# Attention pipeline reordered: relu placement, one-step sparsemax thresholds with immediate settling, and embeddings emptied by the scalar engine into an SBUF buffer

A Trainium2 kernel in raw Bass, reviewed for correctness before it was run.

## The reference

~~~python
import numpy as np
import jax
import jax.numpy as jnp
def _softmax(x, axis=-1):
    return jax.nn.softmax(x, axis=axis)
def _gelu(x):
    return jax.nn.gelu(x, approximate=True)
def _silu(x):
    return jax.nn.silu(x)
def _sigmoid(x):
    return jax.nn.sigmoid(x)
def _layernorm(x, axis=-1, eps=1e-05):
    m = jnp.mean(x, axis=axis, keepdims=True)
    v = jnp.var(x, axis=axis, keepdims=True)
    return (x - m) / jnp.sqrt(v + eps)
def _scatter_add(tgt, idx, src, axis=0):
    return tgt.at[idx].add(src)
def _segment_sum(src, seg, n):
    return jax.ops.segment_sum(src, seg, n)
kernel_name = 'mk_audio_tower_d1_tok_audfeat512_r4_236433'
def setup_inputs(seed: int=0):
    np.random.seed(seed)
    _w = jnp.asarray
    def _rec_inputs():
        import jax
        import jax.numpy as jnp
        _rk = jax.random.key(seed)
        x = -0.0003702 + 0.999946 * jax.random.normal(jax.random.fold_in(_rk, 1), (16, 64, 750), jnp.float32)
        return x
    x = _rec_inputs()
    def _L0_tok_setup():
        import jax, jax.numpy as jnp
        import numpy as np
        PATCH_SIZE = 200
        EMBED_DIM = 128
        IN_FEATURES = 2 * (PATCH_SIZE // 2 + 1)
        HIDDEN = 4 * IN_FEATURES
        key = jax.random.key(seed)
        k_x, k_w1, k_b1, k_w2, k_b2 = jax.random.split(key, 5)
        scale1 = 1.0 / np.sqrt(IN_FEATURES)
        scale2 = 1.0 / np.sqrt(HIDDEN)
        return {'x': jax.random.normal(k_x, (64, 64, 1000), dtype=jnp.float32), 'w1': jax.random.normal(k_w1, (IN_FEATURES, HIDDEN), dtype=jnp.float32) * scale1, 'b1': jax.random.normal(k_b1, (HIDDEN,), dtype=jnp.float32) * scale1, 'w2': jax.random.normal(k_w2, (HIDDEN, EMBED_DIM), dtype=jnp.float32) * scale2, 'b2': jax.random.normal(k_b2, (EMBED_DIM,), dtype=jnp.float32) * scale2}
    _L0_tok_all = _L0_tok_setup()
    _L0_tok_in = {k: v for k, v in _L0_tok_all.items() if k in ('w1', 'b1', 'w2', 'b2')}
    del _L0_tok_all
    def _L0_attn_setup():
        import jax, jax.numpy as jnp
        import numpy as np
        HEADS = 8
        DIM_HEAD = 64
        SCALE = DIM_HEAD ** (-0.5)
        DIM = 128
        INNER = HEADS * DIM_HEAD
        def sparsemax(z):
            n = z.shape[-1]
            z_sorted = jnp.flip(jnp.sort(z, axis=-1), axis=-1)
            cssv = jnp.cumsum(z_sorted, axis=-1)
            r = jnp.arange(1, n + 1, dtype=z.dtype)
            support = 1.0 + r * z_sorted > cssv
            k = jnp.sum(support, axis=-1, keepdims=True)
            tau = (jnp.take_along_axis(cssv, k - 1, axis=-1) - 1.0) / k.astype(z.dtype)
            return jnp.maximum(z - tau, 0.0)
        key = jax.random.key(seed)
        k1, k2, k3, k4 = jax.random.split(key, 4)
        B, N = (2, 512)
        x = jax.random.normal(k1, (B, N, DIM), dtype=jnp.float32)
        W_qkv = jax.random.normal(k2, (DIM, 3 * INNER), dtype=jnp.float32) * DIM ** (-0.5)
        W_out = jax.random.normal(k3, (INNER, DIM), dtype=jnp.float32) * INNER ** (-0.5)
        b_out = jax.random.normal(k4, (DIM,), dtype=jnp.float32) * 0.02
        return {'x': x, 'W_qkv': W_qkv, 'W_out': W_out, 'b_out': b_out}
    _L0_attn_all = _L0_attn_setup()
    _L0_attn_in = {k: v for k, v in _L0_attn_all.items() if k in ('W_qkv', 'W_out', 'b_out')}
    del _L0_attn_all
    def _L0_ffn_setup():
        import jax, jax.numpy as jnp
        import numpy as np
        B, T, D = (4, 2048, 128)
        E, F, CAP = (8, 512, 1024)
        key = jax.random.key(seed)
        ks = jax.random.split(key, 6)
        s = 0.02
        return {'x': jax.random.normal(ks[0], (B, T, D), dtype=jnp.float32), 'Wr': jax.random.normal(ks[1], (D, E), dtype=jnp.float32) * s, 'W1': jax.random.normal(ks[2], (E, D, F), dtype=jnp.float32) * s, 'b1': jax.random.normal(ks[3], (E, F), dtype=jnp.float32) * s, 'W2': jax.random.normal(ks[4], (E, F, D), dtype=jnp.float32) * s, 'b2': jax.random.normal(ks[5], (E, D), dtype=jnp.float32) * s}
    _L0_ffn_all = _L0_ffn_setup()
    _L0_ffn_in = {k: v for k, v in _L0_ffn_all.items() if k in ('Wr', 'W1', 'b1', 'W2', 'b2')}
    del _L0_ffn_all
    return {'x': x, 'L0_tok_w1': _L0_tok_in['w1'], 'L0_tok_b1': _L0_tok_in['b1'], 'L0_tok_w2': _L0_tok_in['w2'], 'L0_tok_b2': _L0_tok_in['b2'], 'L0_attn_W_qkv': _L0_attn_in['W_qkv'], 'L0_attn_W_out': _L0_attn_in['W_out'], 'L0_attn_b_out': _L0_attn_in['b_out'], 'L0_ffn_Wr': _L0_ffn_in['Wr'], 'L0_ffn_W1': _L0_ffn_in['W1'], 'L0_ffn_b1': _L0_ffn_in['b1'], 'L0_ffn_W2': _L0_ffn_in['W2'], 'L0_ffn_b2': _L0_ffn_in['b2']}
def reference(x, L0_tok_w1, L0_tok_b1, L0_tok_w2, L0_tok_b2, L0_attn_W_qkv, L0_attn_W_out, L0_attn_b_out, L0_ffn_Wr, L0_ffn_W1, L0_ffn_b1, L0_ffn_W2, L0_ffn_b2):
    import jax
    import jax.numpy as jnp
    def _L0_tok_ref(x, w1, b1, w2, b2):
        import jax, jax.numpy as jnp
        import numpy as np
        PATCH_SIZE = 200
        EMBED_DIM = 128
        IN_FEATURES = 2 * (PATCH_SIZE // 2 + 1)
        HIDDEN = 4 * IN_FEATURES
        B, C, T = x.shape
        P = PATCH_SIZE
        pad = -T % P
        if pad:
            x = jnp.pad(x, ((0, 0), (0, 0), (0, pad)))
            T = T + pad
        S = T // P
        xp = x.reshape(B, C, S, P)
        fr = jnp.fft.rfft(xp, axis=-1)
        feats = jnp.concatenate([jnp.abs(fr), jnp.angle(fr)], axis=-1)
        h = jax.nn.gelu(feats @ w1 + b1, approximate=False)
        out = h @ w2 + b2
        return out.reshape(B, C * S, EMBED_DIM)
    def _L0_attn_ref(x, W_qkv, W_out, b_out):
        import jax, jax.numpy as jnp
        import numpy as np
        HEADS = 8
        DIM_HEAD = 64
        SCALE = DIM_HEAD ** (-0.5)
        DIM = 128
        INNER = HEADS * DIM_HEAD
        def sparsemax(z):
            n = z.shape[-1]
            z_sorted = jnp.flip(jnp.sort(z, axis=-1), axis=-1)
            cssv = jnp.cumsum(z_sorted, axis=-1)
            r = jnp.arange(1, n + 1, dtype=z.dtype)
            support = 1.0 + r * z_sorted > cssv
            k = jnp.sum(support, axis=-1, keepdims=True)
            tau = (jnp.take_along_axis(cssv, k - 1, axis=-1) - 1.0) / k.astype(z.dtype)
            return jnp.maximum(z - tau, 0.0)
        B, N, _ = x.shape
        qkv = x @ W_qkv
        q, k, v = jnp.split(qkv, 3, axis=-1)
        def to_heads(t):
            return t.reshape(B, N, HEADS, DIM_HEAD).transpose(0, 2, 1, 3)
        q, k, v = (to_heads(q), to_heads(k), to_heads(v))
        sim = jnp.einsum('bhid,bhjd->bhij', q, k) * SCALE
        attn = sparsemax(sim)
        out = jnp.einsum('bhij,bhjd->bhid', attn, v)
        out = out.transpose(0, 2, 1, 3).reshape(B, N, INNER)
        return out @ W_out + b_out
    def _L0_ffn_ref(x, Wr, W1, b1, W2, b2):
        import jax, jax.numpy as jnp
        import numpy as np
        B, T, D = (4, 2048, 128)
        E, F, CAP = (8, 512, 1024)
        Bb, Tt, Dd = x.shape
        N = Bb * Tt
        C = min(CAP, N)
        x_flat = x.reshape(N, Dd)
        logits = x_flat @ Wr
        probs = jax.nn.softmax(logits, axis=0)
        vals, idx = jax.lax.top_k(probs.T, C)
        selected = x_flat[idx]
        h = jax.nn.gelu(jnp.einsum('ecd,edf->ecf', selected, W1) + b1[:, None, :], approximate=False)
        out_e = jnp.einsum('ecf,efd->ecd', h, W2) + b2[:, None, :]
        weighted = vals[..., None] * out_e
        output = jnp.zeros_like(x_flat).at[idx.reshape(-1)].add(weighted.reshape(-1, Dd))
        return output.reshape(Bb, Tt, Dd)
    h = _L0_tok_ref(x, L0_tok_w1, L0_tok_b1, L0_tok_w2, L0_tok_b2)
    h = h + _L0_attn_ref(_layernorm(h, axis=-1), L0_attn_W_qkv, L0_attn_W_out, L0_attn_b_out)
    h = h + _L0_ffn_ref(_layernorm(h, axis=-1), L0_ffn_Wr, L0_ffn_W1, L0_ffn_b1, L0_ffn_W2, L0_ffn_b2)
    return h
_drawn_inputs = setup_inputs
def setup_inputs(seed=0):
    import zlib
    import numpy as np
    out = dict(_drawn_inputs(seed))
    spreads = {}
    factors = {'L0_tok_b1': 6.599,
     'L0_tok_b2': 8.0,
     'L0_attn_b_out': 8.0,
     'L0_ffn_Wr': 64.0,
     'L0_ffn_W1': 64.0,
     'L0_ffn_b1': 64.0,
     'L0_ffn_W2': 64.0,
     'L0_ffn_b2': 64.0}
    for name, (base, spread) in spreads.items():
        noise = np.random.default_rng([zlib.crc32(name.encode()), seed]).standard_normal(out[name].shape)
        drawn = base * np.exp(spread * noise) if base else spread * noise
        out[name] = jnp.asarray(drawn.astype(out[name].dtype))
    for name, factor in factors.items():
        out[name] = (out[name] * factor).astype(out[name].dtype)
    return out
~~~

## The kernel before

This version passed the check below.

Parts that the change does not touch are left out, as marked.

~~~python
import math
from contextlib import ExitStack
import numpy as np
import concourse.bass as bass
from concourse import mybir
ds = bass.ds
class Tally:
    def __init__(self, sem):
        self.sem, self.base, self.k = sem, 0, 0
    def up(self, n=1):
        self.k += n
        return self.base + self.k
    def now(self):
        return self.base + self.k
    def enter(self, i, start, per):
        self.start, self.per, self.outer = start, per, self.base + self.k
        self.base, self.k = self.outer + (i - start) * per, 0
    def leave(self, trips):
        assert self.k == self.per, (self.k, self.per)
        self.base, self.k = self.outer + trips * self.per, 0
class Counts:
    def __init__(self, sems):
        self.t = {n: Tally(s) for n, s in sems.items()}
    def up(self, name, n=1):
        return self.t[name].up(n)
    def job(self, s):
        return s, self.t[f"slot{s}"].up()
    def enter(self, i, start, per):
        self.loop = per
        for n, k in per.items():
            self.t[n].enter(i, start, k)
    def leave(self, trips):
        for n in self.loop:
            self.t[n].leave(trips)
PLAN = [("turn", 0), ("turn", 1), ("out", 1), ("score", 4), ("mix", 0), ("score", 5), ("mix", 1), ("relu", 2),
        ("emb", 0), ("relu", 3),
        ("turn", 2), ("turn", 3), ("score", 6), ("mix", 2), ("score", 7), ("mix", 3), ("col2", 0), ("col1", 0),
        ("qk", 0), ("relu", 4), ("qk", 1), ("qk", 2), ("relu", 5), ("qk", 3), ("v", 0), ("v", 1),
        ("turn", 4), ("turn", 5), ("next", 0), ("mix", 4), ("next", 1), ("mix", 5), ("logit", 0), ("out", 0),
        ("hid", 0), ("relu", 6), ("hid", 1), ("relu", 7),
        ("turn", 6), ("turn", 7), ("next", 2), ("mix", 6), ("next", 3), ("mix", 7),
        ("hid", 2), ("relu next", 0), ("hid", 3), ("relu next", 1)]
NO_JOB = ("mix", "relu", "relu next")
BEFORE = ("emb", "col1", "qk", "v", "next", "relu next")
AFTER = (("out", 1), ("col2", 0), ("logit", 0))
START = [("first", 0), ("first", 1), ("first", 2), ("first", 3), ("emb", 0), ("col1", 0), ("qk", 0), ("qk", 1),
         ("qk", 2), ("qk", 3), ("next", 0), ("next", 1), ("v", 0), ("v", 1), ("next", 2), ("next", 3),
         ("hid", 0), ("hid", 1), ("relu next", 0), ("hid", 2), ("relu next", 1), ("hid", 3)]
END = [("out", 1), ("col2", 0), ("logit", 0)]
def walk(c, plan, skip=()):
    at = 0
    for kind, n in plan:
        job = None
        if kind not in NO_JOB:
            if kind not in skip and (kind, n) not in skip:
                job = c.job(at % 3)
            at += 1
        elif kind == "mix" and n % 4 == 0:
            c.heads = c.job(3)
        if kind not in skip and (kind, n) not in skip:
            yield kind, n, job
def per_round(rounds):
    n = {f"slot{s}": 0 for s in range(4)}
    at = 0
    for kind, k in PLAN:
        if kind not in NO_JOB:
            n[f"slot{at % 3}"] += rounds
            at += 1
        elif kind == "mix" and k % 4 == 0:
            n["slot3"] += rounds
    return n
def audio_tower(nc, x, tok_w1, tok_b1, tok_w2, tok_b2, w_qkv, w_out, b_out, w_r, e_w1, e_b1, e_w2, e_b2,
                cos_c, sin_c, out):
    f32, bf16, i32 = mybir.dt.float32, mybir.dt.bfloat16, mybir.dt.int32
    ALU, ACT, AX = mybir.AluOpType, mybir.ActivationFunctionType, mybir.AxisListType
    RMAX, RADD = bass.bass_isa.ReduceOp.max, bass.bass_isa.ReduceOp.add
    P = 128
    B, CH, T = x.shape
    PATCH = 200
    S = -(-T // PATCH)
    BINS = PATCH // 2 + 1
    HALF = PATCH // 2
    HID = tok_w1.shape[1]
    D = tok_w2.shape[1]
    MT = 7
    MW = -(-HID // MT)
    MS = [min(MW, HID - MW * m) for m in range(MT)]
    ROWS = B * CH
    XT = ROWS // P
    NTOK = ROWS * S
    NT = NTOK // P
    G = NTOK // 512
    SEQ = NTOK // B
    HEADS, DH = 8, 64
    INNER = HEADS * DH
    E = w_r.shape[1]
    F = e_w1.shape[2]
    CAP = min(1024, NTOK)
    CT = CAP // P
    EPS = 1e-5
    TINY = 1e-36
    SIGN, PI_BITS = -2147483648, 0x40490FDB
    LOWEST = -3.0e38
    rows2 = nc.dram_tensor("rows2", (NTOK, D), f32, kind="Internal").ap()
    ctx = ExitStack()
    with ctx:
        def sb(name, shape, dt=f32):
            return ctx.enter_context(nc.sbuf_tensor(name, shape, dt))
# ... lines 109 to 150 left out
        w2t = sb("w2t", [MW, MT, D])
        b2b = sb("b2b", [P, D])
        bob = sb("bob", [P, D])
        wqkv = sb("wqkv", [P, 3 * INNER])
        wo = sb("wo", [P, INNER // P, D])
        wr = sb("wr", [P, E])
        h = sb("h", [P, NT, D])
        hid = sb("hid", [MW, MT, 512])
        stats = sb("stats", [P, 4, 6])
        mv = sb("mv", [P, 4, 2])
        var_eps = sb("var_eps", [P, 4])
        rstd = sb("rstd", [P, 4])
        zero = sb("zero", [P, 1])
        minus_half = sb("minus_half", [P, 4])
        xn = sb("xn", [P, 4, D])
        xn2 = sb("xn2", [P, 4, D])
        cut = front()
        qk = [cut([P, 8, 512]) for i in range(2)]
        v_sb = [cut([P, 4, INNER]) for i in range(2)]
        NS = 4
        sc = [cut([P, 4, SEQ]) for i in range(NS)]
        prob = [cut([P, 4, SEQ]) for i in range(NS)]
        prob_t = [cut([P, 4, SEQ]) for i in range(2)]
        o_t = cut([P, 4, SEQ])
        cut = back()
        cut([P, 2 * NTOK])
        sc2 = cut([P, 8, SEQ])
        x2_t = cut([P, 512])
        xcur = sb("xcur", [P, 512])
        top = sb("top", [P, 8, 16])
        csum = sb("csum", [P, 8, 16])
        cand = sb("cand", [P, 8, 16])
        tau = sb("tau", [P, 2, 8])
        minus_tau = sb("minus_tau", [P, 2, 8])
        above = sb("above", [P, 8])
        more = sb("more", [P, 2, 3])
        more_all = sb("more_all", [P, 2, 3], i32)
        seg16 = sb("seg16", [P, 8, 16])
        inv16 = sb("inv16", [P, 8, 16])
        r_sum = sb("r_sum", [P, 4])
        r_cnt = sb("r_cnt", [P, 4])
        go_w = sb("go_w", [P, 32])
        go_t = sb("go_t", [P, 32])
        go_4 = sb("go_4", [P, 4])
        go = sb("go", [P, 1], i32)
        ident = sb("ident", [P, P])
        lg = sb("lg", [P, E, NT])
        c8 = [sb(f"c8_{i}", [P, E]) for i in range(8)]
        BITS = 30
        thr = sb("thr", [P, E], i32)
# ... lines 201 to 246 left out
        ps = [ctx.enter_context(nc.psum_tensor(f"ps{i}", [P, 1024], f32)) for i in range(4)]
        names = ["slot0", "slot1", "slot2", "slot3",
# ... lines 249 to 251 left out
                 "mag_ok", "den_ok", "ratio_ok", "atan_ok", "feat_ok", "ve_ok", "rstd_ok", "xn_ok",
                 "xn2_ok", "relu_ok", "tau_ok", "more_ok", "pool_held", "held", "anymore_ok", "rows_out",
                 "mx_in", "mx_ok", "ex_in", "ex_ok", "sm_in", "sm_ok", "cnt_in", "rk_in", "hot_ok",
                 "slots_ok", "ew_in0", "ew_in1", "xg_in0", "xg_in1", "xg_used", "y_ok", "y_out", "y_free", "ew_used"]
        sems = {n: None if n.startswith("slot") and n[4:].isdigit() else ctx.enter_context(nc.semaphore(n))
                for n in names}
        block = ctx.enter_context(nc.Block())
        def layernorm(v, c, tiles, to):
            v.drain()
            for j in range(4):
                v.bn_stats(stats[:, j, :], tiles[:, j, :])
            v.drain()
            for j in range(4):
                v.bn_aggr(mv[:, j, :], stats[:, j, :])
            v.drain()
            v.tensor_scalar(var_eps[:, :], mv[:, :, 1], EPS, None, ALU.add).then_inc(sems["ve_ok"], 1)
            v.wait_ge(sems["rstd_ok"], c.up("rstd_ok"))
            for j in range(4):
                last = v.tensor_scalar(to[:, j, :], tiles[:, j, :], mv[:, j, 0:1], rstd[:, j:j + 1],
                                       ALU.subtract, ALU.mult)
            return last
        @block.sync
        def _(sp):
            c = Counts(sems)
            for n in ("free0", "free1", "free2", "free3", "fold_used", "ratio_ok", "rows_out"):
                sp.sem_inc(sems[n], 1)
            xr = x.rearrange("b c t -> (b c) t")
            with sp.Fori(0, NTOK // 1024) as i:
# ... lines 280 to 304 left out
        def _(g):
# ... lines 306 to 327 left out
            def anymore(d):
                g.wait_ge(sems["more_ok"], c.up("more_ok"))
                g.sem_inc(sems["pool_held"], 1)
                g.partition_all_reduce(more_all[:, d % 2, :], more[:, d % 2, :], P, RMAX)\
                    .then_inc(sems["anymore_ok"], 1)
            def attention_round(first=False, last=False):
                if not first:
                    power()
# ... lines 336 to 354 left out
            anymore(1)
            attention_round(first=True)
            with g.Fori(0, G // 2 - 2) as r:
                c.enter(r, 0, {"ve_ok": 4, "more_ok": 8})
# ... lines 359 to 371 left out
            def gather(e, p):
                g.wait_ge(sems["slots_ok"], e + 1)
                g.wait_ge(sems["xg_used"], e + 1)
                g.sem_inc(sems["pool_held"], 1)
                for s in range(CT):
                    g.indirect_dma_start(xg[p][:, s, :], None, rows2[:, :],
                                         bass.IndirectOffsetOnAxis(ap=gather_at[p][:, s:s + 1], axis=0))\
                        .then_inc(sems[f"xg_in{p}"], 16)
            def scatter(e, p, first=False):
                g.wait_ge(sems["y_ok"], e + 1)
                if not first:
                    g.wait_ge(sems["y_out"], e * (16 * CT))
                g.sem_inc(sems["y_free"], 1)
                for s in range(CT):
                    g.indirect_dma_start(orow[:, :], bass.IndirectOffsetOnAxis(ap=add_at[p][:, s:s + 1], axis=0),
                                         y[p][:, s, :], None, compute_op=ALU.add)\
                        .then_inc(sems["y_out"], 16)
            g.sem_inc(sems["y_free"], 1)
            gather(0, 0)
            gather(1, 1)
            gather(2, 0)
            scatter(0, 0, first=True)
            with g.Fori(0, (E - 4) // 2) as n:
                for p in range(2):
# ... lines 396 to 402 left out
        def _(a):
# ... lines 404 to 408 left out
            for m in range(MT):
                a.dma_start(w2t[0:MS[m], m, :], tok_w2[m * MW:m * MW + MS[m], :]).then_inc(sems["tok_w_in"], 16)
                a.dma_start(b1c[0:MS[m], m:m + 1], tok_b1[m * MW:m * MW + MS[m]].rearrange("(p a) -> p a", a=1))\
                    .then_inc(sems["tok_w_in"], 16)
            a.dma_start(b2b[:, :], tok_b2.partition_broadcast(P)).then_inc(sems["tok_w_in"], 16)
            a.dma_start(bob[:, :], b_out.partition_broadcast(P)).then_inc(sems["tok_w_in"], 16)
            a.dma_start(wqkv[:, :], w_qkv).then_inc(sems["att_w_in"], 16)
            a.dma_start(wo[:, :, :], w_out.rearrange("(k p) d -> p k d", p=P)).then_inc(sems["att_w_in"], 16)
            a.dma_start(wr[:, :], w_r).then_inc(sems["att_w_in"], 16)
            def filled(job):
                a.wait_ge(sems[f"full{job[0]}"], job[1])
            def empty(job, dst, cols, func=ACT.Copy, **kw):
                filled(job)
                s = job[0]
                a.activation(dst, ps[s][:, 0:cols], func, **kw).then_inc(sems[f"free{s}"], 1)
            with a.Fori(0, NTOK // 1024) as i:
                c.enter(i, 0, {f"slot{s}": 1 for s in range(4)} | {"msq_ok": 1})
                jobs = [c.job(s) for s in range(4)]
                for s, (k, dst) in enumerate(((BINS, even_t), (HALF - 1, odd_t))):
                    filled(jobs[s])
                    for t in range(2):
                        last = a.activation(
                            dst[:, t * 512:(t + 1) * 512].rearrange("k (r s) -> k s r", s=S),
                            ps[s][0:k, t * 512:(t + 1) * 512].rearrange("k (s r) -> k s r", s=S), ACT.Copy)
                    last.then_inc(sems[f"free{s}"], 1)
                filled(jobs[2])
                a.wait_ge(sems["ratio_ok"], i + 1)
                a.activation(re[:, :], ps[2][0:BINS, :], ACT.Copy).then_inc(sems["free2"], 1)
                a.drain().then_inc(sems["re_ok"], 1)
                a.wait_ge(sems["msq_ok"], c.up("msq_ok"))
                a.activation(f_mag[:, ds(i * 1024, 1024)], mag_sq[:, :], ACT.Sqrt).then_inc(sems["mag_ok"], 1)
                c.leave(NTOK // 1024)
            a.wait_ge(sems["ratio_ok"], NTOK // 1024 + 1)
            with a.Fori(0, G) as t:
                a.activation(f_ang[:, ds(t * 512, 512)], f_ang[:, ds(t * 512, 512)], ACT.Arctan)\
                    .then_inc(sems["atan_ok"], 1)
            a.wait_ge(sems["tok_w_in"], 16 * (6 + 2 * MT))
            def attention_round(t, p, plan=PLAN, skip=()):
                for kind, n, job in walk(c, plan, skip):
                    if kind in ("first", "hid"):
                        filled(job)
                        for m in range(2 * n, min(2 * n + 2, MT)):
                            last = a.activation(hid[0:MS[m], m, :], ps[job[0]][0:MS[m], m % 2 * 512:(m % 2 + 1) * 512],
                                                ACT.Gelu, bias=b1c[0:MS[m], m:m + 1])
                        last.then_inc(sems[f"free{job[0]}"], 1)
                    elif kind == "col1":
                        empty(job, xcur[:, :], 512)
                    elif kind == "col2":
                        empty(job, x2_t[:, :], 512)
                    elif kind == "qk":
                        empty(job, qk[1 - p][:, 2 * n:2 * n + 2, :].rearrange("p a n -> p (a n)"), 1024,
                              scale=DH ** -0.5 if n < 2 else 1.0)
                    elif kind == "v":
                        empty(job, v_sb[1 - p][:, 2 * n:2 * n + 2, :].rearrange("p a n -> p (a n)"), 1024)
                    elif kind in ("score", "next"):
                        empty(job, sc[n % NS][:, :, :].rearrange("p a n -> p (a n)"), 1024)
                    elif kind in ("relu", "relu next"):
                        a.wait_ge(sems["tau_ok"], (t + 1 if kind == "relu next" else t) * 4 + (n // 2 + 1))
                        for r in range(4):
                            a.activation(prob[n % NS][:, r, :], sc[n % NS][:, r, :], ACT.Relu,
                                         bias=minus_tau[:, n // 2 % 2, n % 2 * 4 + r:n % 2 * 4 + r + 1])
                        a.drain().then_inc(sems["relu_ok"], 1)
                    elif kind == "turn":
                        empty(job, prob_t[n % 2][:, :, :].rearrange("p a n -> p (a n)"), 1024)
                    elif kind == "mix" and n % 4 == 3:
                        empty(c.heads, o_t[:, :, :].rearrange("p a n -> p (a n)"), 1024)
            attention_round(-1, 1, START)
            attention_round(0, 0, skip=AFTER)
# ... lines 477 to 481 left out
            attention_round(G - 3, 1)
            attention_round(G - 2, 0, skip=("hid",))
            attention_round(G - 1, 1, skip=("hid",) + BEFORE)
            attention_round(G, 0, END)
            a.wait_ge(sems["ex_in"], 1)
            a.activation(pr[:, :, :], lg[:, :, :], ACT.Exp).then_inc(sems["ex_ok"], 1)
            c.up("slot0", BITS // 2 + 3)
            def expert_columns():
                empty(c.job(2), xg_t[:, :], 1024)
            def expert_gelus(n, p):
                a.wait_ge(sems[f"ew_in{p}"], (n + 1) * 64)
                for m in range(F // P):
                    empty(c.job(m % 2), eh[:, m, :], 1024, ACT.Gelu, bias=eb1[p][:, m:m + 1])
            c.up("slot3", 2)
            expert_columns()
# ... lines 497 to 507 left out
        def _(t_):
            c = Counts(sems)
            mm = nc.tensor.matmul
            def slot(job):
                c.hidden.pop(job[0], None)
                t_.wait_ge(sems[f"free{job[0]}"], job[1])
                return ps[job[0]]
            def emptied(job):
                t_.wait_ge(sems[f"free{job[0]}"], job[1] + 1)
            def done(job, ins):
                ins.then_inc(sems[f"full{job[0]}"], 1)
            c.hidden = {}
            t_.sem_inc(sems["xg_used"], 2)
            t_.wait_ge(sems["const"], 1)
            t_.wait_ge(sems["tok_w_in"], 16 * (6 + 2 * MT))
            t_.wait_ge(sems["att_w_in"], 48)
            with t_.Fori(0, NTOK // 1024) as i:
# ... lines 525 to 532 left out
                for s, basis, cols in ((2, cosb, even_t), (3, sinb, odd_t)):
                    emptied(jobs[s - 2])
                    o = slot(jobs[s])
                    for q in range(2):
# ... lines 537 to 539 left out
                c.leave(NTOK // 1024)
            def attention_round(t, p, plan=PLAN, skip=()):
                c.hidden = {s: (s, c.t[f"slot{s}"].now()) for s in range(3)}
                qkv, turned, heads = [], {}, {1: (3, c.t["slot3"].now())}
                for kind, n, job in walk(c, plan, skip):
                    if kind in ("first", "hid"):
                        g = t + 1 if kind == "first" else t + 2
                        if n == 0:
                            t_.wait_ge(sems["feat_ok"], g + 1)
                        o = slot(job)
                        if kind == "first":
                            c.hidden[job[0]] = job
                        for m in range(2 * n, min(2 * n + 2, MT)):
# ... lines 553 to 555 left out
                        done(job, last)
                    elif kind == "emb":
                        o = slot(job)
                        for gelu in c.hidden.values():
# ... lines 560 to 705 left out
            def expert_out(p, hidden):
                for job in hidden:
                    emptied(job)
                job = c.job(3)
                o = slot(job)
# ... lines 711 to 731 left out
        def _(v):
            c = Counts(sems)
            def filled(job):
                v.wait_ge(sems[f"full{job[0]}"], job[1])
                return ps[job[0]]
            def emptied(job):
                v.wait_ge(sems[f"free{job[0]}"], job[1] + 1)
            def free(job, ins):
                ins.then_inc(sems[f"free{job[0]}"], 1)
            v.sem_inc(sems["ew_used"], 2)
            v.wait_ge(sems["const"], 1)
            v.memset(x_cur[:, :, T:S * PATCH], 0.0)
# ... lines 744 to 746 left out
            def fold(i):
                xv = x_cur[:, :, :].rearrange("p t (s n) -> p (t s) n", n=PATCH)
                v.wait_ge(sems["x_in"], (i + 1) * 16)
                v.tensor_copy(even[:, :, 0:BINS:HALF], xv[:, :, 0:BINS:HALF])
                v.tensor_tensor(even[:, :, 1:HALF], xv[:, :, 1:HALF], xv[:, :, PATCH - 1:HALF:-1], ALU.add)\
                    .then_inc(sems["fold"], 1)
                v.tensor_tensor(odd[:, :, :], xv[:, :, 1:HALF], xv[:, :, PATCH - 1:HALF:-1], ALU.subtract)\
                    .then_inc(sems["fold"], 1)
                v.drain().then_inc(sems["fold_used"], 1)
            def phases(i, more):
                jobs = [c.job(s) for s in range(4)]
                o = filled(jobs[3])
                free(jobs[3], v.tensor_scalar(im[:, :], o[0:BINS, :], 0.0, None, ALU.add))
                v.drain().then_inc(sems["im_ok"], 1)
                v.tensor_scalar(den[:, :].bitcast(i32), im[:, :].bitcast(i32), SIGN, PI_BITS,
# ... lines 762 to 767 left out
                v.wait_ge(sems["sq_ok"], c.up("sq_ok"))
                v.scalar_tensor_tensor(mag_sq[:, :], re_sq[:, :], TINY, im_sq[:, :], ALU.add, ALU.add)\
                    .then_inc(sems["msq_ok"], 1)
                v.wait_ge(sems["mag_ok"], c.up("mag_ok"))
# ... lines 772 to 774 left out
                v.drain()
                v.tensor_tensor(den[:, :], den[:, :], re[:, :], ALU.add)
                v.drain()
                v.reciprocal(den[:, :], den[:, :]).then_inc(sems["den_ok"], 1)
                v.wait_ge(sems["ratio_ok"], i + 2)
                v.sem_inc(sems["held"], 1)
                v.drain()
            fold(0)
            with v.Fori(0, NTOK // 1024 - 1) as i:
                c.enter(i, 0, {f"slot{s}": 1 for s in range(4)} | {"re_ok": 1, "sq_ok": 1, "mag_ok": 1})
                phases(i, True)
                c.leave(NTOK // 1024 - 1)
            phases(NTOK // 1024 - 1, False)
            with v.Fori(0, G) as t:
                v.wait_ge(sems["atan_ok"], t + 1)
                fa = f_ang[:, ds(t * 512, 512)]
                v.scalar_tensor_tensor(fa, fa, 2.0, f_cor[:, ds(t * 512, 512)], ALU.mult, ALU.add)\
                    .then_inc(sems["feat_ok"], 1)
            v.wait_ge(sems["tok_w_in"], 16 * (6 + 2 * MT))
            def largest(d, jobs):
                for u in range(2):
                    emptied(jobs[u])
                v.sem_inc(sems["held"], 1)
                v.drain()
                for r in range(8):
                    v.max(top[:, r, 0:8], sc[(2 * d + r // 4) % NS][:, r % 4, :])
            def largest16(d):
                v.drain()
                for r in range(8):
                    v.match_replace(sc2[:, r, :], top[:, r, 0:8], sc[(2 * d + r // 4) % NS][:, r % 4, :], LOWEST)
                v.drain()
                for r in range(8):
                    v.max(top[:, r, 8:16], sc2[:, r, :])
                v.drain()
            def thresholds(d):
                q = d % 2
                v.tensor_tensor_scan(csum[:, :, :].rearrange("p r n -> p (r n)"),
                                     seg16[:, :, :].rearrange("p r n -> p (r n)"),
                                     top[:, :, :].rearrange("p r n -> p (r n)"), 0.0, ALU.mult, ALU.add)
                v.drain()
                v.scalar_tensor_tensor(cand[:, :, :], csum[:, :, :], -1.0, inv16[:, :, :], ALU.add, ALU.mult)
                v.drain()
                v.tensor_reduce(tau[:, q, :], cand[:, :, :], AX.X, ALU.max)
                v.drain()
                v.tensor_tensor(above[:, :], top[:, :, 15], tau[:, q, :], ALU.is_gt)
                v.drain()
                v.tensor_reduce(more[:, q, 0:2], above[:, :].rearrange("p (u r) -> p u r", r=4), AX.X, ALU.max)
                v.tensor_reduce(more[:, q, 2:3], above[:, :], AX.X, ALU.max)
                v.drain().then_inc(sems["more_ok"], 1)
            def newton(d, u):
                z, ta = sc[(2 * d + u) % NS], tau[:, d % 2, 4 * u:4 * u + 4]
                for r in range(4):
                    v.scalar_tensor_tensor(sc2[:, r, :], z[:, r, :], ta[:, r:r + 1], zero[:, :].to_broadcast([P, SEQ]),
                                           ALU.subtract, ALU.max, accum_out=r_sum[:, r:r + 1])
                    v.tensor_scalar(sc2[:, 4 + r, :], z[:, r, :], ta[:, r:r + 1], None, ALU.is_gt, ALU.add,
                                    accum_out=r_cnt[:, r:r + 1])
                v.drain()
                v.tensor_scalar(r_sum[:, :], r_sum[:, :], -1.0, None, ALU.add)
                v.tensor_scalar(r_cnt[:, :], r_cnt[:, :], 1.0, None, ALU.max)
                v.drain()
# ... lines 835 to 839 left out
                v.drain()
                v.tensor_tensor(ta, ta, r_cnt[:, :], ALU.add)
                v.tensor_reduce(r_sum[:, 0:1], go_t[:, :], AX.X, ALU.max)
                v.drain()
# ... lines 844 to 850 left out
            def again(d, u, depth):
                newton(d, u)
                with v.If(v.value_load(go[0:1, 0:1], min_val=0, max_val=1) > 0):
                    if depth:
                        again(d, u, depth - 1)
                    else:
                        with v.Fori(0, 24):
                            with v.If(v.value_load(go[0:1, 0:1], min_val=0, max_val=1) > 0):
                                newton(d, u)
            def settle(d):
                q = d % 2
                v.wait_ge(sems["anymore_ok"], c.up("anymore_ok"))
                v.sem_inc(sems["held"], 1)
                with v.If(v.value_load(more_all[0:1, q, 2:3], min_val=0, max_val=1) > 0):
                    for u in range(2):
                        with v.If(v.value_load(more_all[0:1, q, u:u + 1], min_val=0, max_val=1) > 0):
                            again(d, u, 2)
                v.drain()
                v.tensor_scalar(minus_tau[:, q, :], tau[:, q, :], -1.0, None, ALU.mult).then_inc(sems["tau_ok"], 1)
            def attention_round(t, skip=()):
                jobs = {(k, n): job for k, n, job in walk(c, PLAN, skip)}
                first, last = ("out", 1) not in jobs, ("emb", 0) not in jobs
                def duo(kind, n):
                    return [jobs[kind, n], jobs[kind, n + 1]]
                if not first:
                    residual(jobs["out", 1], t - 1, 1)
                settle(1)
                if not first:
                    second_norm(t - 1)
                largest(2, duo("score", 4))
                largest16(2)
                thresholds(2)
                if not last:
                    embeddings(jobs["emb", 0], t + 1)
                largest(3, duo("score", 6))
                settle(2)
                largest16(3)
                thresholds(3)
                if not last:
                    largest(0, duo("next", 0))
                settle(3)
                if not first:
                    logits(jobs["logit", 0], t - 1)
                residual(jobs["out", 0], t, 0)
                if not last:
                    largest16(0)
                    thresholds(0)
                    largest(1, duo("next", 2))
                    settle(0)
                    largest16(1)
                    thresholds(1)
            def residual(job, t, b):
                o = filled(job)
                tiles = h[:, ds(t * 4 + 2 * b, 2), :]
                free(job, v.tensor_tensor(tiles, tiles, o[:, 0:2 * D].rearrange("p (j d) -> p j d", d=D), ALU.add))
            def embeddings(job, t):
                tiles = h[:, ds(t * 4, 4), :]
                free(job, v.tensor_tensor(tiles, filled(job)[:, 0:512].rearrange("p (j d) -> p j d", d=D),
                                          b2b[:, :].unsqueeze(1).to_broadcast([P, 4, D]), ALU.add))
                layernorm(v, c, tiles, xn).then_inc(sems["xn_ok"], 1)
                v.drain()
                v.tensor_tensor(tiles, tiles, bob[:, :].unsqueeze(1).to_broadcast([P, 4, D]), ALU.add)
            def second_norm(t):
                v.wait_ge(sems["rows_out"], t * 16 + 1)
                v.sem_inc(sems["held"], 1)
                layernorm(v, c, h[:, ds(t * 4, 4), :], xn2).then_inc(sems["xn2_ok"], 1)
            def logits(job, t):
                free(job, v.tensor_copy(lg[:, :, ds(t * 4, 4)].rearrange("p e j -> p j e"),
                                        filled(job)[:, 0:4 * E].rearrange("p (j e) -> p j e", e=E)))
            jobs = {(k, n): job for k, n, job in walk(c, START)}
            embeddings(jobs["emb", 0], 0)
            largest(0, [jobs["next", 0], jobs["next", 1]])
            largest16(0)
            thresholds(0)
            largest(1, [jobs["next", 2], jobs["next", 3]])
            settle(0)
            largest16(1)
            thresholds(1)
            attention_round(0, AFTER)
            with v.Fori(0, G // 2 - 2) as r:
                c.enter(r, 0, per_round(2) | {"rstd_ok": 4, "anymore_ok": 8})
                attention_round(r * 2 + 1)
                attention_round(r * 2 + 2)
                c.leave(G // 2 - 2)
            attention_round(G - 3)
            attention_round(G - 2, ("hid",))
            attention_round(G - 1, ("hid",) + BEFORE)
            jobs = {(k, n): job for k, n, job in walk(c, END)}
            residual(jobs["out", 1], G - 1, 1)
            second_norm(G - 1)
            logits(jobs["logit", 0], G - 1)
            def over_tokens(m):
                return m[:, :].unsqueeze(2).to_broadcast([P, E, NT])
            def flat(m):
                return m[:, :, :].rearrange("p e j -> p (e j)")
            v.drain()
            v.tensor_reduce(c8[0][:, :], lg[:, :, :], AX.X, ALU.max).then_inc(sems["mx_in"], 1)
            v.wait_ge(sems["mx_ok"], 1)
            v.tensor_tensor(lg[:, :, :], lg[:, :, :], over_tokens(c8[1]), ALU.subtract).then_inc(sems["ex_in"], 1)
            v.wait_ge(sems["ex_ok"], 1)
            v.tensor_reduce(c8[2][:, :], pr[:, :, :], AX.X, ALU.add).then_inc(sems["sm_in"], 1)
            v.wait_ge(sems["sm_ok"], 1)
            v.reciprocal(c8[3][:, :], c8[3][:, :])
# ... lines 954 to 963 left out
            with v.Fori(0, BITS // 2) as n:
                c.enter(n, 0, {"slot0": 1})
                v.drain()
                v.tensor_tensor(thr_c[:, :, :], thr[:, :].unsqueeze(1).to_broadcast([P, 3, E]), step_i[:, :, :],
                                ALU.bitwise_or)
                v.drain()
                v.tensor_tensor(tmp3[:, :, :].rearrange("p k (e j) -> p k e j", e=E),
                                pr[:, :, :].unsqueeze(1).to_broadcast([P, 3, E, NT]),
                                thr_c[:, :, :].bitcast(f32).unsqueeze(3).to_broadcast([P, 3, E, NT]), ALU.is_ge)
                v.drain()
                v.tensor_reduce(c24[:, :, :], tmp3[:, :, :].rearrange("p k (e j) -> p k e j", e=E), AX.X, ALU.add)\
                    .then_inc(sems["cnt_in"], 1)
                v.tensor_scalar(step_i[:, :, :], step_i[:, :, :], 2, None, ALU.logical_shift_right)
                o = filled(c.job(0))
                counted(v.tensor_scalar(met[:, :, :], o[:, 0:3 * E].rearrange("p (k e) -> p k e", e=E), float(CAP), None,
                                        ALU.is_ge))
                v.drain()
                v.tensor_reduce(n_met[:, :], met[:, :, :].rearrange("p k e -> p e k"), AX.X, ALU.add)
                v.drain()
                v.tensor_tensor(keep_b[:, :], n_met[:, :], step_f[:, :], ALU.mult)
# ... lines 984 to 987 left out
            v.drain()
            thr_b = thr[:, :].bitcast(f32).unsqueeze(2).to_broadcast([P, E, NT])
            v.tensor_tensor(gt[:, :, :], pr[:, :, :], thr_b, ALU.is_gt)
            v.tensor_tensor(eq[:, :, :], pr[:, :, :], thr_b, ALU.is_equal)
            v.drain()
            v.tensor_reduce(c8[4][:, :], gt[:, :, :], AX.X, ALU.add).then_inc(sems["cnt_in"], 1)
            filled(c.job(0))
            v.tensor_scalar(c8[5][:, :], ps[0][:, 0:E], -1.0, float(CAP), ALU.mult, ALU.add).then_inc(sems["free0"], 1)
            def ranks(mask):
                v.drain().then_inc(sems["rk_in"], 1)
                filled(c.job(0))
                v.tensor_copy(flat(tot), ps[0][:, 512:512 + E * NT])
                v.drain()
                v.tensor_tensor_scan(flat(rank), flat(seg32), flat(tot), 0.0, ALU.mult, ALU.add)
                v.drain()
                v.tensor_tensor(flat(rank), flat(rank), flat(tot), ALU.subtract)
                v.drain()
                v.tensor_tensor(flat(rank), flat(rank), ps[0][:, 0:E * NT], ALU.add).then_inc(sems["free0"], 1)
                v.drain()
            ranks(eq)
# ... lines 1008 to 1010 left out
            v.drain()
            v.tensor_tensor(sel[:, :, :], eq[:, :, :], gt[:, :, :], ALU.add)
            ranks(sel)
            v.tensor_copy(rank_i[:, :, :], rank[:, :, :])
# ... lines 1015 to 1019 left out
            v.tensor_copy(hi_f[:, :, :], hi_i[:, :, :])
            v.tensor_copy(vals[:, :, :, 0], iota_r[:, 0:NT].unsqueeze(1).to_broadcast([P, E, NT]))
            v.tensor_copy(vals[:, :, :, 1], iota_p[:, :].unsqueeze(1).to_broadcast([P, E, NT]))
            v.tensor_copy(half16[:, :, :], pr[:, :, :])
            v.drain()
# ... lines 1025 to 1034 left out
            def one_hots(e):
# ... lines 1036 to 1049 left out
                v.drain().then_inc(sems["hot_ok"], 1)
            def slots(n, p, first=False):
                e = n * 2 + p
                job = c.job(3)
# ... lines 1054 to 1097 left out
_INS = ['x', 'L0_tok_w1', 'L0_tok_b1', 'L0_tok_w2', 'L0_tok_b2', 'L0_attn_W_qkv', 'L0_attn_W_out', 'L0_attn_b_out',
        'L0_ffn_Wr', 'L0_ffn_W1', 'L0_ffn_b1', 'L0_ffn_W2', 'L0_ffn_b2']
_OUT = ((16, 256, 128), 'float32')
# ... lines 1101 to 1107 left out
def build(nc, shapes):
    args = [nc.dram_tensor(f"in_{n}_dram", shape, dt, kind="ExternalInput").ap() for n, shape, dt in shapes]
    cosines, sines = spectrum_bases()
    cos_c = nc.dram_tensor("cosines", cosines.shape, mybir.dt.float32, kind="ExternalInput").ap()
    sin_c = nc.dram_tensor("sines", sines.shape, mybir.dt.float32, kind="ExternalInput").ap()
    out = nc.dram_tensor("out_0_dram", _OUT[0], mybir.dt.float32, kind="ExternalOutput").ap()
# ... lines 1114 to 1130 left out
~~~

## The change

The change shortens the wait between score tiles and their sparsemax output. The vector engine now finishes one pair of tiles (top sixteen, threshold, settle) before it starts the next, and each relu moves in the plan to where its threshold should be ready. The embedding product is now copied out of PSUM by the scalar engine into a new buffer `emb`. Its PSUM slot is therefore released early, and the vector engine adds the bias from SBUF when it gets there.

~~~diff
--- before.py
+++ after.py
@@ -31,16 +31,16 @@
             self.t[n].enter(i, start, k)
     def leave(self, trips):
         for n in self.loop:
             self.t[n].leave(trips)
-PLAN = [("turn", 0), ("turn", 1), ("out", 1), ("score", 4), ("mix", 0), ("score", 5), ("mix", 1), ("relu", 2),
-        ("emb", 0), ("relu", 3),
-        ("turn", 2), ("turn", 3), ("score", 6), ("mix", 2), ("score", 7), ("mix", 3), ("col2", 0), ("col1", 0),
-        ("qk", 0), ("relu", 4), ("qk", 1), ("qk", 2), ("relu", 5), ("qk", 3), ("v", 0), ("v", 1),
-        ("turn", 4), ("turn", 5), ("next", 0), ("mix", 4), ("next", 1), ("mix", 5), ("logit", 0), ("out", 0),
-        ("hid", 0), ("relu", 6), ("hid", 1), ("relu", 7),
-        ("turn", 6), ("turn", 7), ("next", 2), ("mix", 6), ("next", 3), ("mix", 7),
-        ("hid", 2), ("relu next", 0), ("hid", 3), ("relu next", 1)]
+PLAN = [("turn", 0), ("turn", 1), ("out", 1), ("score", 4), ("mix", 0), ("relu", 2), ("score", 5), ("mix", 1),
+        ("relu", 3), ("emb", 0),
+        ("turn", 2), ("turn", 3), ("score", 6), ("mix", 2), ("score", 7), ("mix", 3), ("relu", 4), ("col2", 0),
+        ("col1", 0), ("qk", 0), ("qk", 1), ("relu", 5), ("qk", 2), ("qk", 3), ("v", 0), ("v", 1),
+        ("turn", 4), ("turn", 5), ("next", 0), ("mix", 4), ("next", 1), ("relu", 6), ("mix", 5), ("logit", 0),
+        ("out", 0), ("hid", 0), ("relu", 7), ("hid", 1),
+        ("turn", 6), ("turn", 7), ("next", 2), ("mix", 6), ("next", 3), ("mix", 7), ("relu next", 0),
+        ("hid", 2), ("relu next", 1), ("hid", 3)]
 NO_JOB = ("mix", "relu", "relu next")
 BEFORE = ("emb", "col1", "qk", "v", "next", "relu next")
 AFTER = (("out", 1), ("col2", 0), ("logit", 0))
 START = [("first", 0), ("first", 1), ("first", 2), ("first", 3), ("emb", 0), ("col1", 0), ("qk", 0), ("qk", 1),
@@ -175,8 +175,9 @@
         cut = back()
         cut([P, 2 * NTOK])
         sc2 = cut([P, 8, SEQ])
         x2_t = cut([P, 512])
+        emb = cut([P, 512])
         xcur = sb("xcur", [P, 512])
         top = sb("top", [P, 8, 16])
         csum = sb("csum", [P, 8, 16])
         cand = sb("cand", [P, 8, 16])
@@ -450,8 +451,10 @@
                         for m in range(2 * n, min(2 * n + 2, MT)):
                             last = a.activation(hid[0:MS[m], m, :], ps[job[0]][0:MS[m], m % 2 * 512:(m % 2 + 1) * 512],
                                                 ACT.Gelu, bias=b1c[0:MS[m], m:m + 1])
                         last.then_inc(sems[f"free{job[0]}"], 1)
+                    elif kind == "emb":
+                        empty(job, emb[:, :], 512)
                     elif kind == "col1":
                         empty(job, xcur[:, :], 512)
                     elif kind == "col2":
                         empty(job, x2_t[:, :], 512)
@@ -797,18 +800,17 @@
                 v.sem_inc(sems["held"], 1)
                 v.drain()
                 for r in range(8):
                     v.max(top[:, r, 0:8], sc[(2 * d + r // 4) % NS][:, r % 4, :])
-            def largest16(d):
+            def thresholds(d):
+                q = d % 2
                 v.drain()
                 for r in range(8):
                     v.match_replace(sc2[:, r, :], top[:, r, 0:8], sc[(2 * d + r // 4) % NS][:, r % 4, :], LOWEST)
                 v.drain()
                 for r in range(8):
                     v.max(top[:, r, 8:16], sc2[:, r, :])
                 v.drain()
-            def thresholds(d):
-                q = d % 2
                 v.tensor_tensor_scan(csum[:, :, :].rearrange("p r n -> p (r n)"),
                                      seg16[:, :, :].rearrange("p r n -> p (r n)"),
                                      top[:, :, :].rearrange("p r n -> p (r n)"), 0.0, ALU.mult, ALU.add)
                 v.drain()
@@ -873,41 +875,39 @@
                 def duo(kind, n):
                     return [jobs[kind, n], jobs[kind, n + 1]]
                 if not first:
                     residual(jobs["out", 1], t - 1, 1)
-                settle(1)
-                if not first:
                     second_norm(t - 1)
                 largest(2, duo("score", 4))
-                largest16(2)
                 thresholds(2)
                 if not last:
                     embeddings(jobs["emb", 0], t + 1)
+                settle(2)
                 largest(3, duo("score", 6))
-                settle(2)
-                largest16(3)
                 thresholds(3)
+                settle(3)
                 if not last:
                     largest(0, duo("next", 0))
-                settle(3)
                 if not first:
                     logits(jobs["logit", 0], t - 1)
+                if not last:
+                    thresholds(0)
                 residual(jobs["out", 0], t, 0)
                 if not last:
-                    largest16(0)
-                    thresholds(0)
+                    settle(0)
                     largest(1, duo("next", 2))
-                    settle(0)
-                    largest16(1)
                     thresholds(1)
+                    settle(1)
             def residual(job, t, b):
                 o = filled(job)
                 tiles = h[:, ds(t * 4 + 2 * b, 2), :]
                 free(job, v.tensor_tensor(tiles, tiles, o[:, 0:2 * D].rearrange("p (j d) -> p j d", d=D), ALU.add))
             def embeddings(job, t):
                 tiles = h[:, ds(t * 4, 4), :]
-                free(job, v.tensor_tensor(tiles, filled(job)[:, 0:512].rearrange("p (j d) -> p j d", d=D),
-                                          b2b[:, :].unsqueeze(1).to_broadcast([P, 4, D]), ALU.add))
+                emptied(job)
+                v.sem_inc(sems["held"], 1)
+                v.tensor_tensor(tiles, emb[:, :].rearrange("p (j d) -> p j d", d=D),
+                                b2b[:, :].unsqueeze(1).to_broadcast([P, 4, D]), ALU.add)
                 layernorm(v, c, tiles, xn).then_inc(sems["xn_ok"], 1)
                 v.drain()
                 v.tensor_tensor(tiles, tiles, bob[:, :].unsqueeze(1).to_broadcast([P, 4, D]), ALU.add)
             def second_norm(t):
@@ -919,14 +919,13 @@
                                         filled(job)[:, 0:4 * E].rearrange("p (j e) -> p j e", e=E)))
             jobs = {(k, n): job for k, n, job in walk(c, START)}
             embeddings(jobs["emb", 0], 0)
             largest(0, [jobs["next", 0], jobs["next", 1]])
-            largest16(0)
             thresholds(0)
+            settle(0)
             largest(1, [jobs["next", 2], jobs["next", 3]])
-            settle(0)
-            largest16(1)
             thresholds(1)
+            settle(1)
             attention_round(0, AFTER)
             with v.Fori(0, G // 2 - 2) as r:
                 c.enter(r, 0, per_round(2) | {"rstd_ok": 4, "anymore_ok": 8})
                 attention_round(r * 2 + 1)
~~~

## The check

The check is the build for the chip, then a run in the instruction-level simulator with its race detector on. The run must end, and the outputs must be finite and agree with the reference within bounds. The ways it can end:

A. it passes
B. a data race: two accesses to the same memory (SBUF, PSUM or DRAM) that nothing orders, a PSUM bank conflict among them
C. a semaphore race: a wait that different increments can meet, or an increment or clear that is not ordered with a wait and can change what the wait sees
D. deadlock or hang: instructions wait on each other for ever, whether the build finds the cycle, the simulator stops, or the run times out
E. NaN or inf turns up in an output or on the way
F. wrong values: finite, but they differ from the reference by more than the check allows
G. a read of memory that was never written or still holds another tile's data, or an access out of bounds
H. the build refuses the kernel: no space, an operand or instruction that the hardware rules do not allow, or a check of the builder such as low-precision accumulation
I. the chip stops the program with an error

## The review, before the run

**Job and slot numbering.** With the relus removed, the old and new PLAN give the same sequence: turn0, turn1, out1, score4, mix0, score5, mix1, emb, and so on to hid2, hid3. Relus are in NO_JOB, so every slot and job number is unchanged. `per_round` is still right. Safe.

**Settle counts.** START now has two settles and a full round has 2, 3, 0, 1. That is four per round and 8 per two-round trip, matching `"anymore_ok": 8`. The last round has two. The order stays 0,1,2,3, so the `tau_ok` targets `t*4 + (n//2+1)` still name the right settle. The visible `more_ok` and `ve_ok` production order is unchanged, so the pool engine's sequence should still fit. Safe.

**minus_tau, two halves.** The relu that last read the half must precede each rewrite.
- settle(2) follows the waits for score 4 and 5, which the scalar engine empties after "relu next 1".
- settle(3) follows score 6/7, after relu 3.
- settle(0) follows next 0/1, after relu 5.
- settle(1) follows next 2/3, after relu 7.

Each relu group ends in `a.drain()`. Safe.

**sc and prob, four buffers each.** Score 6 and 7 follow relu 2 and 3, next 0 and 1 follow relu 4 and 5, and next 2 and 3 follow relu 6 and 7. Each relu has waited on `tau_ok`, so the vector engine's reads of sc are over. relu n rewrites prob[n%4] after turn n-4 was emptied. Safe.

**Deadlock.** relu 4 needs settle(2), which needs score 4/5 and emb emptied; all are earlier on the scalar engine. relu 6 needs settle(3), hence score 6/7. "relu next 0" needs settle(0), hence next 0/1, logit and out0, none of which waits on it. No cycle found.

**emb after the first use.** `empty(job, emb[:, :], 512)` increments free, and the vector engine waits for `job[1] + 1`, correct with the initial increment. The next overwrite follows col1, which depends on `xn_ok`, so the previous read is done. Skipped rounds agree on both engines. Safe in steady state.

**emb at START: least trusted.** `emb` is cut from `back()` after `cut([P, 2 * NTOK])`, sc2 and x2_t. With NTOK 4096 this is bytes 43008 to 45055 of each partition's share of that region. The 32 KiB skipped matches f_mag and f_ang, which stay live. A third [BINS, NTOK] array, f_cor, is dead after feature correction and is the natural occupant of the next 16 KiB. Then emb covers f_cor columns 2560–3071, chunk t=5 of the vector loop that reads `f_cor[:, ds(t * 512, 512)]`.

What orders that read before the first scalar write of emb? The PE's START wait is `t_.wait_ge(sems["feat_ok"], g + 1)` with g = 0, which proves only chunk 0. The scalar engine has finished all its Arctans, but `atan_ok` runs towards the vector engine and says nothing about its reads. The gelus and the emb product add no vector wait. So nothing orders chunk 5's read before the write.

Earlier neighbours escaped this. sc2 is written by the vector engine itself, behind its own drains. x2_t is skipped in round 0 through AFTER. qk, v and sc come after `xn_ok`, which the vector engine raises only after the whole loop. After the Arctans, emb is the first scalar write into the shared regions that precedes `xn_ok`. In time the vector engine is probably several gelus ahead, so values would come out right, but a detector that wants ordering would object.

The allocation of f_cor is not shown. If it lies elsewhere and that span is otherwise unused, the change passes. A size limit on the region is a smaller risk.

**Numerics.** The arithmetic is unchanged; an fp32 copy is added. Two SBUF inputs both start at partition 0. Safe.

A 36%, B 52%, C 2%, D 3%, E 1%, F 2%, G 1%, H 3%, I 0%.

Forecast: B.

## The result

The version failed with a data race.

~~~text
RaceCondition: Single-core race (core 0)
WRITE(back) without proper synchronization with prior op READ(back) which is DVE instruction #49, but this WRITE is only synchronized with DVE instructions through #44.
Prior Instruction I-4052 : DVE TensorScalarPtr out=[dt.float32@back_set:R[DVE_tmp_4050][[12288, 101], [1, 512]]] in=[dt.float32@back_set:R[DVE_tmp_4050][[12288, 101], [1, 512]], 2, dt.float32@back_set:R[DVE_tmp_4057][[12288, 101], [1, 512]]] op0=AluOpType.mult reverse0=False op1=AluOpType.add reverse1=False apply_transpose=False is_tensor_scalar_addr=False is_scalar_tensor_tensor=True is_tensor_tensor_scan=False negate_second_output=False  update:S[feat_ok]++1
Current Instruction I-765 : ACT Activation wait:S[full1]>=6 out=[dt.float32@back_set+10752:[[12288, 128], [1, 512]]] in=[dt.float32@ps1_set:[[1024, 128], [1, 512]], 0, 1, 0] func=ActivationFunctionType.Copy  update:S[free1]++1
~~~

## The repair

A later version passed the same check. Against the failing version:

~~~diff
--- before.py
+++ after.py
@@ -170,19 +170,19 @@
         NS = 4
         sc = [cut([P, 4, SEQ]) for i in range(NS)]
         prob = [cut([P, 4, SEQ]) for i in range(NS)]
         prob_t = [cut([P, 4, SEQ]) for i in range(2)]
         o_t = cut([P, 4, SEQ])
         cut = back()
         cut([P, 2 * NTOK])
         sc2 = cut([P, 8, SEQ])
         x2_t = cut([P, 512])
-        emb = cut([P, 512])
+        emb = sb("emb", [P, 512])
         xcur = sb("xcur", [P, 512])
         top = sb("top", [P, 8, 16])
         csum = sb("csum", [P, 8, 16])
         cand = sb("cand", [P, 8, 16])
         tau = sb("tau", [P, 2, 8])
         minus_tau = sb("minus_tau", [P, 2, 8])
         above = sb("above", [P, 8])
         more = sb("more", [P, 2, 3])
         more_all = sb("more_all", [P, 2, 3], i32)
~~~

## Why

**The fault.** The change adds `emb = cut([P, 512])` to the region handed out by `back()` and lets the scalar engine write it with `empty(job, emb[:, :], 512)`. Those bytes also hold an operand of the feature correction, and nothing orders its last read before the first such write.

**Place.** NTOK is 16 × 64 × 4 = 4096. The cuts before `emb` take 2 × 4096 = 8192 floats, then 8 × 256 = 2048 for `sc2`, then 512 for `x2_t`. `emb` therefore starts at float 10752, which the tool prints as `back_set+10752`. The partition step of 12288 in the message is 3 × 4096, so each partition of `back` is as long as three arrays of NTOK floats. Float 10752 lies 2560 = 5 × 512 past the second of them. If the third is `f_cor`, `emb` covers exactly the slice `f_cor[:, ds(t * 512, 512)]` at t = 5. That is the second tensor input of the printed `scalar_tensor_tensor`.

**Which write.** The tool's write waits for `S[full1]>=6`. Slot 1 gets one job in each of the four spectrum trips, a fifth for `("first", 1)`, and a sixth for `("emb", 0)`, fifth job in START, 4 % 3 = 1. So this is the START `emb`.

**Order of events.**
1. The scalar engine runs its eight Arctans (G = 8). Each raises `atan_ok`, on which the vector engine waits. That orders the vector engine after the scalar engine, not the reverse.
2. The vector engine corrects chunk after chunk and raises `feat_ok` each time.
3. For START, the scalar engine calls `attention_round(-1, 1, START)`; with the same t on the tensor engine, whose call is in the lines left out, g = 0. The tensor engine's `t_.wait_ge(sems["feat_ok"], g + 1)` asks for 1, so it proves chunk 0 only.
4. The scalar engine's Gelus follow those matmuls, the embedding product follows the Gelus, and the copy into `emb` follows on `full1`. No further wait on the vector engine joins this chain before `emb`.

The tool says the write is ordered "through #44" while the read is #49. Five instructions apart is what chunk 0 and chunk 5 give at one counted instruction per trip. Nothing orders chunk 5's read before the write.

Before the change the vector engine read the embedding product straight from PSUM, so after its Arctans, which write `f_ang` in `back`, the scalar engine wrote nothing there this early. `sc2` is written by the vector engine itself, behind its own `v.drain()` calls. `x2_t` is first written by `col2`, which AFTER leaves out of round 0.

**The repair.** One line, `emb = sb("emb", [P, 512])`, gives `emb` memory of its own, at 2 KiB per partition. Read and write no longer share bytes, so this is a cure and does not merely silence the check. The remaining lines of the hunk are unchanged context. The reordered PLAN, the merged `thresholds`, the earlier `settle` calls and `emptied(job)` in `embeddings` all stay, and the repaired version passes. They are therefore not the cause of this failure.

Another cure would be to make the START wait ask for at least `feat_ok` 6 (not run). It would keep the shared bytes and hold the first matmuls back.

**Not settled.** The allocation of `f_cor` is in the lines left out, and the read's address is a register in the message. That it is chunk 5 of `f_cor` rests on the offset arithmetic and the instruction count.

## On a chip

The ordering is missing on a chip too: the Trainium skill's page "Trainium Architecture — The Big Picture" says engines run independently, and that unsynchronised access to the same memory is a real hazard. If the scalar copy overtook the vector engine's chunk 5, embedding values would be added to the angles in place of the correction, giving finite but wrong features. By the code, all eight Arctans and the seven Gelus of the first hidden tile come before the copy, so the vector engine is probably well ahead and the harm would seldom appear; no run shows it either way.

## The review in hindsight

The review was right and named the exact bytes. The deciding step was to ask of the new buffer what had lived there before: "emb covers f_cor columns 2560–3071, chunk t=5 of the vector loop". It then asked what the PE's wait proves: `t_.wait_ge(sems["feat_ok"], g + 1)` with g = 0 "proves only chunk 0". It also noticed that `atan_ok` points the wrong way to protect the read. The tool's offset 10752 and the gap from #44 to #49 agree with both numbers.

It separated START from steady state, which mattered: the same buffer is ordered in later rounds, and only its first use collides. It also checked why `sc2`, `x2_t`, `qk`, `v` and `sc` escaped, so the argument was about `emb` and not about shared regions in general.

The open point, that the allocation of `f_cor` lies in lines left out, was stated honestly and explains the large share left to A. The places it closed as safe (slot numbers, settle counts, `minus_tau`, `sc`, `prob`) were in the version that passed after the one-line repair. No real flaw stands out.

## What to carry to other kernels

When a change cuts a new buffer from a region that earlier phases used, work out its offset, name the old array and the slice under it, and find the last accesses to that slice, reads and writes, on every engine and DMA queue. Then follow the first write's waits back to each of them: a counting wait proves only the trips it counts, so a wait for 1 covers trip 0 and not trip 5. Do this for the start-up use separately from the steady state, and again when the writer moves to another engine, since a semaphore from the writer to the reader does not order the reader's access before the write.
